# A change to a kernel

A Trainium2 kernel in raw Bass. Each change is traced through the code before it is run; then its result is given, and at the end why.

## The reference

~~~python
import numpy as np
import jax
import jax.numpy as jnp
def _softmax(x, axis=-1):
    return jax.nn.softmax(x, axis=axis)
def _gelu(x):
    return jax.nn.gelu(x, approximate=True)
def _silu(x):
    return jax.nn.silu(x)
def _sigmoid(x):
    return jax.nn.sigmoid(x)
def _layernorm(x, axis=-1, eps=1e-05):
    m = jnp.mean(x, axis=axis, keepdims=True)
    v = jnp.var(x, axis=axis, keepdims=True)
    return (x - m) / jnp.sqrt(v + eps)
def _scatter_add(tgt, idx, src, axis=0):
    return tgt.at[idx].add(src)
def _segment_sum(src, seg, n):
    return jax.ops.segment_sum(src, seg, n)
kernel_name = 'mk_cond_resid_d2_seqx_r8_54c99b'
def setup_inputs(seed: int=0):
    np.random.seed(seed)
    _w = jnp.asarray
    def _rec_inputs():
        import jax
        import jax.numpy as jnp
        _rk = jax.random.key(seed)
        x = -0.0003929 + 0.9999 * jax.random.normal(jax.random.fold_in(_rk, 1), (64, 32, 512), jnp.float32)
        _lenS = 32 - jax.random.randint(jax.random.fold_in(_rk, 7), (64,), 0, max(1, 32 // 4) + 1, jnp.int32)
        _lenS2 = 32 - jax.random.randint(jax.random.fold_in(_rk, 8), (64,), 0, max(1, 32 // 4) + 1, jnp.int32)
        itok_B_8_3872 = jax.random.randint(jax.random.fold_in(_rk, 11), (64,), 8, 3873, jnp.int32)
        itok_B_2_6 = jax.random.randint(jax.random.fold_in(_rk, 12), (64,), 2, 7, jnp.int32)
        return (x, itok_B_8_3872, itok_B_2_6)
    x, itok_B_8_3872, itok_B_2_6 = _rec_inputs()
    def _L0_cond_setup():
        import math
        import jax, jax.numpy as jnp
        import numpy as np
        H, N, B, L = (32, 64, 16, 512)
        DT_MIN, DT_MAX = (0.001, 0.1)
        def _get_kernel(log_dt, C, log_A_real, A_imag, length):
            Cc = C[..., 0] + 1j * C[..., 1]
            dt = jnp.exp(log_dt)
            A = -jnp.exp(log_A_real) + 1j * A_imag
            dtA = A * dt[:, None]
            P = dtA[:, :, None] * jnp.arange(length, dtype=jnp.float32)
            Cs = Cc * (jnp.exp(dtA) - 1.0) / A
            K = 2.0 * jnp.einsum('hn,hnl->hl', Cs, jnp.exp(P)).real
            return K
        key = jax.random.key(seed)
        ks = jax.random.split(key, 6)
        u = jax.random.normal(ks[0], (B, H, L), dtype=jnp.float32)
        length = jax.random.randint(ks[1], (B,), 0, L)
        log_dt = jax.random.uniform(ks[2], (H,), dtype=jnp.float32) * (math.log(DT_MAX) - math.log(DT_MIN)) + math.log(DT_MIN)
        C = jax.random.normal(ks[3], (H, N, 2), dtype=jnp.float32)
        log_A_real = jnp.log(0.5 * jnp.ones((H, N), dtype=jnp.float32))
        A_imag = math.pi * jnp.broadcast_to(jnp.arange(N, dtype=jnp.float32), (H, N))
        D = jax.random.normal(ks[4], (H,), dtype=jnp.float32)
        return {'u': u, 'length': length, 'log_dt': log_dt, 'C': C, 'log_A_real': log_A_real, 'A_imag': A_imag, 'D': D}
    _L0_cond_all = _L0_cond_setup()
    _L0_cond_in = {k: v for k, v in _L0_cond_all.items() if k in ('log_dt', 'C', 'log_A_real', 'A_imag', 'D')}
    del _L0_cond_all
    def _L1_cond_setup():
        import jax, jax.numpy as jnp
        import numpy as np
        B, N, H, F = (4, 64, 512, 1376)
        L, R, RANK = (1, 16, 16)
        SCALE = 0.5
        key = jax.random.key(seed)
        ks = jax.random.split(key, 12)
        nrm = lambda k, shape, fan: jax.random.normal(k, shape, jnp.float32) * fan ** (-0.5)
        inp = {'x': jax.random.normal(ks[0], (B, N, H), jnp.float32), 'W_gate': nrm(ks[1], (F, H), H), 'W_up': nrm(ks[2], (F, H), H), 'W_down': nrm(ks[3], (H, F), F), 'A_gate': nrm(ks[4], (L, R, RANK, H), H), 'B_gate': nrm(ks[5], (L, R, F, RANK), RANK), 'A_up': nrm(ks[6], (L, R, RANK, H), H), 'B_up': nrm(ks[7], (L, R, F, RANK), RANK), 'A_down': nrm(ks[8], (L, R, RANK, F), F), 'B_down': nrm(ks[9], (L, R, H, RANK), RANK), 'lora_indices': jax.random.randint(ks[10], (B,), 0, R), 'layer_idx': 0}
        return inp
    _L1_cond_all = _L1_cond_setup()
    _L1_cond_in = {k: v for k, v in _L1_cond_all.items() if k in ('W_gate', 'W_up', 'W_down', 'A_gate', 'B_gate', 'A_up', 'B_up', 'A_down', 'B_down')}
    del _L1_cond_all
    return {'x': x, 'itok_B_8_3872': itok_B_8_3872, 'itok_B_2_6': itok_B_2_6, 'L0_cond_log_dt': _L0_cond_in['log_dt'], 'L0_cond_C': _L0_cond_in['C'], 'L0_cond_log_A_real': _L0_cond_in['log_A_real'], 'L0_cond_A_imag': _L0_cond_in['A_imag'], 'L0_cond_D': _L0_cond_in['D'], 'L1_cond_W_gate': _L1_cond_in['W_gate'], 'L1_cond_W_up': _L1_cond_in['W_up'], 'L1_cond_W_down': _L1_cond_in['W_down'], 'L1_cond_A_gate': _L1_cond_in['A_gate'], 'L1_cond_B_gate': _L1_cond_in['B_gate'], 'L1_cond_A_up': _L1_cond_in['A_up'], 'L1_cond_B_up': _L1_cond_in['B_up'], 'L1_cond_A_down': _L1_cond_in['A_down'], 'L1_cond_B_down': _L1_cond_in['B_down']}
def reference(x, itok_B_8_3872, itok_B_2_6, L0_cond_log_dt, L0_cond_C, L0_cond_log_A_real, L0_cond_A_imag, L0_cond_D, L1_cond_W_gate, L1_cond_W_up, L1_cond_W_down, L1_cond_A_gate, L1_cond_B_gate, L1_cond_A_up, L1_cond_B_up, L1_cond_A_down, L1_cond_B_down):
    import jax
    import jax.numpy as jnp
    def _L0_cond_ref(u, length, log_dt, C, log_A_real, A_imag, D):
        import math
        import jax, jax.numpy as jnp
        import numpy as np
        H, N, B, L = (32, 64, 16, 512)
        DT_MIN, DT_MAX = (0.001, 0.1)
        def _get_kernel(log_dt, C, log_A_real, A_imag, length):
            Cc = C[..., 0] + 1j * C[..., 1]
            dt = jnp.exp(log_dt)
            A = -jnp.exp(log_A_real) + 1j * A_imag
            dtA = A * dt[:, None]
            P = dtA[:, :, None] * jnp.arange(length, dtype=jnp.float32)
            Cs = Cc * (jnp.exp(dtA) - 1.0) / A
            K = 2.0 * jnp.einsum('hn,hnl->hl', Cs, jnp.exp(P)).real
            return K
        Bq, Hq, Lq = u.shape
        mask = (jnp.arange(Lq) < length[:, None]).astype(u.dtype)
        u_m = u * mask[:, None, :]
        kernel = _get_kernel(log_dt, C, log_A_real, A_imag, Lq)
        n = 2 * Lq
        k_f = jnp.fft.rfft(kernel, n=n)
        u_f = jnp.fft.rfft(u_m, n=n)
        y = jnp.fft.irfft(u_f * k_f, n=n)[..., :Lq]
        y = y + u_m * D[:, None]
        return y * mask[:, None, :]
    def _L1_cond_ref(x, W_gate, W_up, W_down, A_gate, B_gate, A_up, B_up, A_down, B_down, lora_indices, layer_idx):
        import jax, jax.numpy as jnp
        import numpy as np
        B, N, H, F = (4, 64, 512, 1376)
        L, R, RANK = (1, 16, 16)
        SCALE = 0.5
        def lora_add(base, inp, A, B):
            Ab = A[layer_idx][lora_indices]
            Bb = B[layer_idx][lora_indices]
            t = jnp.einsum('bri,bni->bnr', Ab, inp)
            return base + jnp.einsum('bor,bnr->bno', Bb, t) * SCALE
        gate = lora_add(jnp.einsum('bnh,fh->bnf', x, W_gate), x, A_gate, B_gate)
        up = lora_add(jnp.einsum('bnh,fh->bnf', x, W_up), x, A_up, B_up)
        act = jax.nn.silu(gate) * up
        down = lora_add(jnp.einsum('bnf,hf->bnh', act, W_down), act, A_down, B_down)
        return down
    x = x + _L0_cond_ref(x, itok_B_8_3872, L0_cond_log_dt, L0_cond_C, L0_cond_log_A_real, L0_cond_A_imag, L0_cond_D)
    x = x + _L1_cond_ref(x, L1_cond_W_gate, L1_cond_W_up, L1_cond_W_down, L1_cond_A_gate, L1_cond_B_gate, L1_cond_A_up, L1_cond_B_up, L1_cond_A_down, L1_cond_B_down, itok_B_2_6, 0)
    return x
_drawn_inputs = setup_inputs
def setup_inputs(seed=0):
    import zlib
    import numpy as np
    out = dict(_drawn_inputs(seed))
    spreads = {'L0_cond_log_A_real': (-0.6931471824645996, 0.2)}
    factors = {}
    for name, (base, spread) in spreads.items():
        noise = np.random.default_rng([zlib.crc32(name.encode()), seed]).standard_normal(out[name].shape)
        drawn = base * np.exp(spread * noise) if base else spread * noise
        out[name] = jnp.asarray(drawn.astype(out[name].dtype))
    for name, factor in factors.items():
        out[name] = (out[name] * factor).astype(out[name].dtype)
    return out
~~~

## The kernel

This version passes the check below. Parts that the changes do not touch are left out, as marked.

~~~python
from contextlib import ExitStack
import concourse.bass as bass
from concourse import mybir
F32 = mybir.dt.float32
F32R = mybir.dt.float32r
I32 = mybir.dt.int32
ALU = mybir.AluOpType
ACT = mybir.ActivationFunctionType
P = 128
NB, NH, NL = 64, 32, 512
KB = NL // P
NM = 64
NF = 1376
FB = -(-NF // P)
FLAST = NF - (FB - 1) * P
R = 16
BT = 4
NT = NB // BT
LR = BT * R
CH = [(0, 512), (512, 512), (1024, NF - 1024)]
NC = len(CH)
BLK = [(0, 4), (4, 4), (8, 3)]
WG = 2 * NF
BW = WG + NL
# ... lines 25 to 30 stand in the diff
LOG2E, LN2_HI = 1.4426950408889634, 0.693359375
LN2_LO = 0.6931471805599453 - LN2_HI
PI = 3.141592653589793
PI_HI = 3.140625
# ... lines 35 to 41 left out
def program(nc, xT, xr, wgu, wd, atab, btab, prm, lens, idx, out):
    top = ExitStack()
    with top:
        def sem(name):
            return top.enter_context(nc.semaphore(name))
        def sb(scope, name, shape, dt=F32):
            return scope.enter_context(nc.sbuf_tensor(name, shape, dt))
# ... lines 49 to 68 stand in the diff
            lvec = sb(pk, "lvec", [P, PA + PB])
# ... lines 70 to 88 stand in the diff
        xt = sb(top, "xt", [P, KB, P])
        x_hi = sb(top, "x_hi", [P, 2, KB, P], F32R)
        x_lo = sb(top, "x_lo", [P, 2, KB, P], F32R)
        h_act = sb(top, "h_act", [P, 2, 512])
        ht_hi = sb(top, "ht_hi", [P, FB, P], F32R)
        ht_lo = sb(top, "ht_lo", [P, FB, P], F32R)
# ... lines 95 to 98 left out
        td_m = sb(top, "td_m", [P, 2, LR])
        td_hi = sb(top, "td_hi", [P, P], F32R)
        td_lo = sb(top, "td_lo", [P, P], F32R)
        ps_g = [top.enter_context(nc.psum_tensor(f"ps_g{i}", [P, 512], F32)) for i in range(2)]
        ps_u = [top.enter_context(nc.psum_tensor(f"ps_u{i}", [P, 512], F32)) for i in range(2)]
        ps_da = top.enter_context(nc.psum_tensor("ps_da", [P, 512], F32))
# ... lines 105 to 122 stand in the diff
        b_in = [sem("b_in0"), sem("b_in1")]
        bd_in = sem("bd_in")
        b_hi, b_lo = sem("b_hi"), sem("b_lo")
        bd_hi, bd_lo = sem("bd_hi"), sem("bd_lo")
        ad_hi, ad_lo = sem("ad_hi"), sem("ad_lo")
        xt_ok, xhi_ok, xlo_ok = sem("xt_ok"), sem("xhi_ok"), sem("xlo_ok")
        a_ps, tm_ok, thi_ok, tlo_ok = sem("a_ps"), sem("tm_ok"), sem("thi_ok"), sem("tlo_ok")
        g_ps, u_ps, silu_ok, act_ok = sem("g_ps"), sem("u_ps"), sem("silu_ok"), sem("act_ok")
        ht_ps, hthi_ok, htlo_ok = sem("ht_ps"), sem("hthi_ok"), sem("htlo_ok")
        res_ps, res_ok = sem("res_ps"), sem("res_ok")
        down_ps, td_ok, td_ps, tdhi_ok, tdlo_ok = (sem("down_ps"), sem("td_ok"), sem("td_ps"), sem("tdhi_ok"),
                                                   sem("tdlo_ok"))
        y_ps, y_ok, y_out = sem("y_ps"), sem("y_ok"), sem("y_out")
        def wait(eng, s, v):
            if not isinstance(v, int) or v > 0:
                eng.wait_ge(s, v)
# ... lines 139 to 146 left out
        pieces = []
        for kb in range(KB):
            for c in range(NC):
                cols = slice(chunk_col(c, 0), chunk_col(c, 0) + 2 * CH[c][1])
                pieces.append((wgu[kb * P:(kb + 1) * P, cols], w_hi[:, kb, cols], w_lo[:, kb, cols], P, (2 * CH[c][1],)))
        for f0 in range(0, FB - 1, 2):
# ... lines 153 to 203 stand in the diff
            def load_a(a, q, ids):
                wait(sp, ag_ok, 2 * a + q)
                wait(sp, ad_lo, 2 * a + q)
                for b in range(BT):
                    src = atab[bass.ds(ids[b], 1), :, :].rearrange("a p n -> (a p) n")
                    sp.dma_start(a_raw[:, b, :], src).then_inc(a_in, 16)
            def load_b(a, q, c, ids):
                n = NC * (2 * a + q) + c
                wait(sp, b_lo, 2 * n - 2)
                slot, w = (NC * q + c) % 2, 2 * CH[c][1]
                for b in range(BT):
                    src = btab[bass.ds(ids[b], 1), :, chunk_col(c, 0):chunk_col(c, 0) + w].rearrange("a r n -> (a r) n")
                    sp.dma_start(b_raw[b * R:(b + 1) * R, slot, 0:w], src).then_inc(b_in[slot], 16)
            def load_bd(a, q, ids):
                wait(sp, bd_lo, 2 * a + q)
                for b in range(BT):
                    src = btab[bass.ds(ids[b], 1), :, WG:BW].rearrange("a r n -> (a r) n")
                    sp.dma_start(bd_raw[b * R:(b + 1) * R, :], src).then_inc(bd_in, 16)
            def store(a, q):
                t = 2 * a + q
# ... lines 224 to 234 stand in the diff
                load_b(a, q, 2, indices(a, q))
                na, nq = (a, 1) if q == 0 else (a + 1, 0)
                if not last:
                    ids = indices(na, nq)
                    load_b(na, nq, 0, ids)
                if not first:
# ... lines 241 to 247 left out
            sp.wait_ge(y_out, 16 * NT)
        @block.gpsimd
        def _(pool):
            nc.gpsimd.memset(zeros[:, :], 0.0).then_inc(consts, 1)
            nc.gpsimd.iota(lvec[:, 0:PA], pattern=[[PB, PA]], base=0, channel_multiplier=0,
                           allow_small_or_imprecise_dtypes=True).then_inc(consts, 1)
            nc.gpsimd.iota(lvec[:, PA:PA + PB], pattern=[[1, PB]], base=0, channel_multiplier=0,
                           allow_small_or_imprecise_dtypes=True).then_inc(consts, 1)
            for i in range(2):
# ... lines 257 to 262 stand in the diff
                                    pattern=[[-1, P]], channel_multiplier=1).then_inc(ident_s, 1)
            nc.gpsimd.memset(amask[:, :, :], SCALE).then_inc(amask_ok, 1)
            pool.wait_ge(amask_ok, 1)
            for h in range(2):
                v = amask[h * LR:(h + 1) * LR, :, :]
                nc.gpsimd.affine_select(out=v, in_=v, compare_op=ALU.is_ge, fill=0.0, base=0,
                                        pattern=[[0, NH], [-R, BT]], channel_multiplier=1).then_inc(amask_ok, 1)
            pool.wait_ge(amask_ok, 3)
            for h in range(2):
                v = amask[h * LR:(h + 1) * LR, :, :]
                nc.gpsimd.affine_select(out=v, in_=v, compare_op=ALU.is_ge, fill=0.0, base=R - 1,
                                        pattern=[[0, NH], [R, BT]], channel_multiplier=-1).then_inc(amask_ok, 1)
            pool.wait_ge(amask_ok, 5)
            def split_lo(n):
# ... lines 277 to 322 stand in the diff
                    act.wait_ge(k_ps, g - 1)
                nc.scalar.activation(e1[0:NM, s, :, :], ab[0:NM, s, :, :], ACT.Sin, bias=half_pi[0:NM, :],
                                     scale=-1.0).then_inc(trig_done, 1)
                nc.scalar.activation(e1[NM:P, s, :, :], rr[NM:P, s, :, :], ACT.Sin).then_inc(trig_done, 1)
# ... lines 327 to 334 stand in the diff
                if first:
                    act.wait_ge(conv_ps, NH // 2)
                    act.wait_ge(stage_lo, len(pieces))
                else:
                    wait(act, u_ps, NC * (t - 1))
                nc.scalar.copy(x_hi[:, q, :, :], xt[:, :, :]).then_inc(xhi_ok, 1)
            def b_hi_part(a, q, c, up):
                n = NC * (2 * a + q) + c
                slot, w = (NC * q + c) % 2, CH[c][1]
                if up == 0:
                    act.wait_ge(b_in[slot], 16 * BT * (chunk_uses(a, q, c) + 1))
                wait(act, u_ps if up else g_ps, n)
                nc.scalar.copy(b_spl[0:LR, up, 0:w], b_raw[:, slot, up * w:(up + 1) * w]).then_inc(b_hi, 1)
            def body(a, q, first, last):
                t = 2 * a + q
                na, nq = (a, 1) if q == 0 else (a + 1, 0)
                act.wait_ge(tm_ok, t + 1)
                wait(act, u_ps, NC * t)
                for up in range(2):
                    src = t_m[up * LR:(up + 1) * LR, :, :].rearrange("p h b -> p (h b)")
                    nc.scalar.copy(t_hi[0:LR, up, :], src).then_inc(thi_ok, 1)
                    nc.scalar.copy(t_hi[LR:P, up, :], src).then_inc(thi_ok, 1)
                if not first:
                    td_hi_part(t - 1)
                def silu(c):
                    n = NC * t + c
                    act.wait_ge(g_ps, n + 1)
                    wait(act, ht_ps, n - 1)
                    s, w = (NC * q + c) % 2, CH[c][1]
                    nc.scalar.activation(h_act[:, s, 0:w], ps_g[s][:, 0:w], ACT.Silu).then_inc(silu_ok, 1)
                def ht_hi_part(c):
                    act.wait_ge(ht_ps, NC * t + c + 1)
                    if c == 0:
                        wait(act, down_ps, t)
# ... lines 369 to 400 left out
                wait(act, y_out, 16 * t)
# ... lines 402 to 405 left out
            def td_hi_part(t):
                act.wait_ge(td_ps, t + 1)
                wait(act, y_ps, t)
# ... lines 409 to 415 left out
        def _(dve):
            count = [0]
            def step(ins, now=True):
                count[0] += 1
                ins.then_inc(steps, 1)
                if now:
                    dve.wait_ge(steps, count[0])
            def sm(i, n=1):
                return small[:, i:i + n, :]
# ... lines 425 to 438 left out
                step(V.scalar_tensor_tensor(out=sm(o), in0=sm(i0), scalar=s, in1=i1, op0=op0, op1=op1))
            step(V.memset(sgn[0:NM, :], 1.0), False)
            step(V.memset(sgn[NM:P, :], -1.0), False)
            prm_ = lambda i, n=1: prm_sb[:, i:i + n, :]
# ... lines 443 to 450 stand in the diff
            step(V.tensor_scalar(sm(13), sm(12), 1 / PI, MAGIC, ALU.mult, ALU.add))
            step(V.tensor_scalar(sm(13), sm(13), MAGIC, None, ALU.subtract))
            step(V.scalar_tensor_tensor(out=sm(14), in0=sm(13), scalar=-PI_HI, in1=sm(12), op0=ALU.mult, op1=ALU.add))
            step(V.scalar_tensor_tensor(out=sm(14), in0=sm(13), scalar=-PI_LO, in1=sm(14), op0=ALU.mult, op1=ALU.add))
            V.tensor_scalar(sm(15).bitcast(I32), sm(14).bitcast(I32), ABS_BITS, None, ALU.bitwise_and).then_inc(ang_in, 1)
            def phases(g):
                s = g % 2
                hs = slice(g * HG, (g + 1) * HG)
                shape = [P, HG, PA + PB]
                lv = lvec[:, :].unsqueeze(1).broadcast_to(shape)
                dai = small[:, DAI, hs].unsqueeze(2).broadcast_to(shape)
                t_, r_, a_ = th[:, s], rr[:, s], ab[:, s]
                step(V.tensor_tensor(r_, dai, lv, ALU.mult))
                step(V.tensor_scalar(t_, r_, 1 / PI, MAGIC, ALU.mult, ALU.add))
                step(V.tensor_scalar(a_, t_, MAGIC, None, ALU.subtract))
# ... lines 466 to 477 stand in the diff
            dve.wait_ge(ang_out, 2)
            SI, CO, EM = 16, 17, 4
            step(V.tensor_tensor(sm(19), sm(SI), sm(SI), ALU.mult))
            step(V.tensor_scalar(sm(20), sm(19), -2.0, 1.0, ALU.mult, ALU.add))
            step(V.tensor_tensor(sm(20), sm(20), sm(EM), ALU.mult))
            step(V.scalar_tensor_tensor(out=sm(20), in0=sm(19), scalar=-2.0, in1=sm(20), op0=ALU.mult, op1=ALU.add))
# ... lines 484 to 501 left out
            step(V.tensor_tensor(sm(25), sm(25), sm(26), ALU.subtract))
            step(V.tensor_tensor(sm(26), prm_(3), sm(24), ALU.mult), False)
            step(V.tensor_tensor(sm(27), prm_(4), sm(23), ALU.mult))
# ... lines 505 to 525 stand in the diff
                pr = small[:, 25, hs].unsqueeze(2).broadcast_to([P, HG, PA])
                pi_ = small[:, 26, hs].unsqueeze(2).broadcast_to([P, HG, PA])
                step(V.scalar_tensor_tensor(out=g_.bitcast(I32), in0=t_.bitcast(I32), scalar=31, in1=g_.bitcast(I32),
                                            op0=ALU.logical_shift_left, op1=ALU.bitwise_xor))
                dve.wait_ge(trig_done, 4 * g + 4)
                w_ = ab[:, s, :, 0:PA]
                step(V.tensor_tensor(w_, c1[:, :, 0:PA], pr, ALU.mult), False)
                step(V.tensor_tensor(c2, c2, pi_, ALU.mult))
# ... lines 534 to 544 stand in the diff
                dve.wait_ge(um_in[slot], 4 * (pair - slot) + 16)
                V.tensor_tensor(two(um[:, slot, :]), two(um[:, slot, :]), mask_in, ALU.mult).then_inc(um_ready, 1)
            def mask_output(pair, slot, first):
# ... lines 548 to 568 stand in the diff
                t = 2 * a + q
                dve.wait_ge(xhi_ok, t + 1)
                V.tensor_tensor(x_lo[:, q, :, :], xt[:, :, :], x_hi[:, q, :, :].bitcast(F32),
                                ALU.subtract).then_inc(xlo_ok, 1)
            def b_lo_part(a, q, c, up):
                n = NC * (2 * a + q) + c
                slot, w = (NC * q + c) % 2, CH[c][1]
                dve.wait_ge(b_hi, 2 * n + up + 1)
                V.tensor_tensor(b_spl[LR:P, up, 0:w], b_raw[:, slot, up * w:(up + 1) * w],
                                b_spl[0:LR, up, 0:w].bitcast(F32), ALU.subtract).then_inc(b_lo, 1)
# ... lines 579 to 581 left out
            def finish(t):
                dve.wait_ge(y_ps, t + 1)
                dve.wait_ge(res_ok, t + 1)
                V.tensor_tensor(y_sb[:, 0:DA_W], y_sb[:, 0:DA_W], ps_da[:, 0:DA_W], ALU.add).then_inc(y_ok, 1)
                V.tensor_tensor(y_sb[:, DA_W:NL], y_sb[:, DA_W:NL], ps_db[:, 0:DB_W], ALU.add).then_inc(y_ok, 1)
            def body(a, q, first, last):
                t = 2 * a + q
                na, nq = (a, 1) if q == 0 else (a + 1, 0)
                dve.wait_ge(a_ps, t + 1)
                wait(dve, tlo_ok, 4 * t)
# ... lines 592 to 594 left out
                for up in range(2):
                    rows = slice(up * LR, (up + 1) * LR)
                    src = t_m[rows, :, :].rearrange("p h b -> p (h b)")
# ... lines 598 to 602 left out
                def gated(c):
# ... lines 604 to 607 left out
                    V.tensor_tensor(h_act[:, s, 0:w], h_act[:, s, 0:w], ps_u[s][:, 0:w], ALU.mult).then_inc(act_ok, 1)
# ... lines 609 to 622 left out
                V.tensor_tensor(cols(wd_lo), ad, cols(wd_hi).bitcast(F32), ALU.subtract).then_inc(ad_lo, 1)
# ... lines 624 to 645 left out
                wait(dve, td_ps, t)
# ... lines 647 to 657 left out
        def _(pe):
            T = nc.tensor
            pe.wait_ge(amask_ok, 5)
# ... lines 661 to 667 stand in the diff
                    pe.wait_ge(k_ready, g - 1)
                for h in range(HG):
# ... lines 670 to 692 stand in the diff
                pe.wait_ge(xt_ok, t + 1)
                wait(pe, res_ok, t)
                if first:
                    pe.wait_ge(amaskt_ok, 1)
                for kb in range(KB):
                    w = a_gu[:, 2 * kb:2 * kb + 2, :, :].rearrange("p g b r -> p (g b r)")
                    ins = T.matmul(ps_x[0][:, 0:P], w, xt[:, kb, :], start=(kb == 0), stop=(kb == KB - 1))
                ins.then_inc(a_ps, 1)
                def base(c, up):
# ... lines 702 to 705 left out
                    if c == 0 and not up:
                        pe.wait_ge(xlo_ok, t + 1)
                    if not up:
                        wait(pe, act_ok, n - 1)
# ... lines 710 to 723 left out
                def transpose_act(c):
# ... lines 725 to 727 left out
                    pe.wait_ge(act_ok, NC * t + c + 1)
                    if c == 0:
                        pe.wait_ge(tm_ok, t + 1)
                    elif c == 1:
                        wait(pe, tdlo_ok, t)
                    else:
                        pe.wait_ge(htlo_ok, (NC + 1) * t + 2)
# ... lines 735 to 793 left out
def kernel(x, itok_B_8_3872, itok_B_2_6, L0_cond_log_dt, L0_cond_C, L0_cond_log_A_real, L0_cond_A_imag, L0_cond_D,
# ... lines 795 to 799 left out
    xT = np.asarray(x).reshape(NB, NH, KB, P).transpose(3, 1, 2, 0).reshape(P, NH * KB * NB)
    xr = xT.reshape(P, NH // 2, 2 * KB * NB)[::-1].transpose(1, 0, 2).reshape(NH // 2 * P, 2 * KB * NB)
# ... lines 802 to 811 left out
    a_gu = np.stack([a_g, a_u], axis=1).transpose(0, 4, 3, 1, 2).reshape(n_ad, P, KB * 2 * R)
# ... lines 813 to 832 left out
~~~

## The check

Each version is built for the chip and then run in the instruction-level simulator with its race detector on. The run must end, and the outputs must be finite and agree with the reference within bounds. A version can fail by a data race, a semaphore race, a deadlock, NaN or inf, wrong values, a read of memory that it has not written, or a refusal by the build. The simulator fills memory that was never written with NaN and refuses most reads of bytes that still belong to an earlier tile. The race detector takes semaphore waits and drains, with what follows from them, as order. Queue order serves between TensorE's matmuls and transposes, except in the row-tile case below; on another engine it does not order a compute instruction's write after an earlier compute instruction's read, whatever the distance. It also counts as data races, when nothing orders them, two engines on one PSUM bank and 32-partition quadrant, reads included; two matmuls from different row tiles of one tiling mode into one bank and quadrant; and two Pool instructions in which different Q7 cores both read or both write the same 16 partitions, the cores being counted from each operand's start partition. A wait on an engine's compute instruction covers its earlier compute instructions. Most reads of SBUF or PSUM bytes last written under another tensor's name are refused, padding included.

## Change 1, to the kernel above

~~~diff
--- before.py
+++ after.py
@@ -25,6 +25,9 @@
 AW = KB * 2 * R + FB * R
 DA_W = 288
 DB_W = NL - DA_W
+RS = 3
+RC = 4
+PAIRS = NH // 2
 PA, PB = 32, 16
 HG = 8
 NG = NH // HG
@@ -49,20 +52,17 @@
         kpad = nc.dram_tensor("kpad", (NH, P + NL), F32, kind="Internal")
         w_hi = sb(top, "w_hi", [P, KB, WG], F32R)
         w_lo = sb(top, "w_lo", [P, KB, WG], F32R)
-        wd_hi = sb(top, "wd_hi", [P, FB, NL + LR], F32R)
-        wd_lo = sb(top, "wd_lo", [P, FB, NL + LR], F32R)
         x = sb(top, "x", [P, NH, KB, NB])
         ident = sb(top, "ident", [P, P])
         amask = sb(top, "amask", [P, NH, BT])
         amask_t = sb(top, "amask_t", [P, LR])
         idx_sb = sb(top, "idx_sb", [1, NB], I32)
-        pa = ExitStack()
-        th = sb(pa, "th", [P, 2, HG, PA + PB])
-        rr = sb(pa, "rr", [P, 2, HG, PA + PB])
-        ab = sb(pa, "ab", [P, 2, HG, PA + PB])
-        e1 = sb(pa, "e1", [P, 2, HG, PA + PB])
-        e2 = sb(pa, "e2", [P, 2, HG, PA])
         with ExitStack() as pk:
+            th = sb(pk, "th", [P, 2, HG, PA + PB])
+            rr = sb(pk, "rr", [P, 2, HG, PA + PB])
+            ab = sb(pk, "ab", [P, 2, HG, PA + PB])
+            e1 = sb(pk, "e1", [P, 2, HG, PA + PB])
+            e2 = sb(pk, "e2", [P, 2, HG, PA])
             gg = sb(pk, "gg", [P, NG, HG, PA + PB])
             small = sb(pk, "small", [P, 28, NH])
             prm_sb = sb(pk, "prm_sb", [P, N_PRM, NH])
@@ -70,19 +70,21 @@
             sgn = sb(pk, "sgn", [P, 1])
             half_pi = sb(pk, "half_pi", [P, 1])
             zeros = sb(pk, "zeros", [NH, P])
-        um = sb(pa, "um", [P, 4, 2 * KB * NB])
-        cv = sb(pa, "cv", [P, 2, 2 * KB * NB])
-        k_sb = sb(pa, "k_sb", [PA, NG, HG, PB])
-        len_i = sb(pa, "len_i", [P, NB], I32)
-        len_f = sb(pa, "len_f", [P, NB])
-        lcol = sb(pa, "lcol", [P, 2, KB])
-        lmask = sb(pa, "lmask", [P, 2, KB, NB])
-        toep = sb(pa, "toep", [P, 2, 2, NL])
-        stage = sb(pa, "stage", [P, 2, 2 * 512])
-        pa.close()
+            k_sb = sb(pk, "k_sb", [PA, NG, HG, PB])
+        wd_hi = sb(top, "wd_hi", [P, FB, NL + LR], F32R)
+        wd_lo = sb(top, "wd_lo", [P, FB, NL + LR], F32R)
+        with ExitStack() as pa:
+            stage = sb(pa, "stage", [P, RS, 2 * 512])
+            toep = sb(pa, "toep", [P, RC, 2, NL])
+            um = sb(pa, "um", [P, RC, 2 * KB * NB])
+            cv = sb(pa, "cv", [P, 2, 2 * KB * NB])
+            len_i = sb(pa, "len_i", [P, NB], I32)
+            len_f = sb(pa, "len_f", [P, NB])
+            lcol = sb(pa, "lcol", [P, 2, KB])
+            lmask = sb(pa, "lmask", [P, 2, KB, NB])
+        a_gu = sb(top, "a_gu", [P, KB * 2, BT, R])
+        a_raw = sb(top, "a_raw", [P, BT, AW])
         b_raw = sb(top, "b_raw", [LR, 2, 2 * 512])
-        a_raw = sb(top, "a_raw", [P, BT, AW])
-        a_gu = sb(top, "a_gu", [P, KB * 2, BT, R])
         bd_raw = sb(top, "bd_raw", [LR, NL])
         b_spl = sb(top, "b_spl", [P, 2, 512], F32R)
         bd_spl = sb(top, "bd_spl", [P, NL], F32R)
@@ -105,18 +107,19 @@
         ps_db = top.enter_context(nc.psum_tensor("ps_db", [P, 512], F32))
         ps_x = [top.enter_context(nc.psum_tensor(f"ps_x{i}", [P, 512], F32)) for i in range(2)]
         ps_k = [ps_da, ps_db]
-        ps_c = [ps_g[0], ps_g[1]]
+        ps_c = [ps_g[0], ps_g[1], ps_u[0], ps_u[1]]
         prm_in, len_in, x_in, idx_in = sem("prm_in"), sem("len_in"), sem("x_in"), sem("idx_in")
-        stage_in = [sem("stage_in0"), sem("stage_in1")]
+        stage_in = [sem(f"stage_in{i}") for i in range(RS)]
         stage_hi, stage_lo = sem("stage_hi"), sem("stage_lo")
         consts, ident_s, amask_ok, amask_ps, amaskt_ok = (sem("consts"), sem("ident_s"), sem("amask_ok"), sem("amask_ps"),
                                                  sem("amaskt_ok"))
+        dar_ok = sem("dar_ok")
         steps = sem("steps")
         logmag, mag_done, trig_in, trig_done = sem("logmag"), sem("mag_done"), sem("trig_in"), sem("trig_done")
         ang_in, ang_out, tab_ready = sem("ang_in"), sem("ang_out"), sem("tab_ready")
         k_ps, k_ready, k_out, zero_out = sem("k_ps"), sem("k_ready"), sem("k_out"), sem("zero_out")
-        toep_in = [sem("toep_in0"), sem("toep_in1")]
-        um_in = [sem(f"um_in{i}") for i in range(4)]
+        toep_in = [sem(f"toep_in{i}") for i in range(RC)]
+        um_in = [sem(f"um_in{i}") for i in range(RC)]
         um_ready, conv_ps, conv_sb, x1_ready = sem("um_ready"), sem("conv_ps"), sem("conv_sb"), sem("x1_ready")
         a_in = sem("a_in")
         ag_ok = sem("ag_ok")
@@ -153,51 +156,83 @@
             pieces.append((wd[f0 * P:(f0 + 2) * P, :].rearrange("(g p) n -> p g n", p=P),
                            wd_hi[:, f0:f0 + 2, 0:NL], wd_lo[:, f0:f0 + 2, 0:NL], P, (2, NL)))
         pieces.append((wd[(FB - 1) * P:NF, :], wd_hi[0:FLAST, FB - 1, 0:NL], wd_lo[0:FLAST, FB - 1, 0:NL], FLAST, (NL,)))
+        NP_GU = KB * NC
         def staged(n):
             shape = pieces[n][4]
             size = shape[0] * (shape[1] if len(shape) > 1 else 1)
-            v = stage[0:pieces[n][3], n % 2, 0:size]
+            v = stage[0:pieces[n][3], n % RS, 0:size]
             return v.rearrange("p (g n) -> p g n", g=2) if len(shape) > 1 else v
+        DT, NAR, DAR, DAI = 8, 9, 10, 11
         block = top.enter_context(nc.Block())
         @block.sync
         def _(sp):
             def load_piece(n):
-                wait(sp, stage_lo, n - 1)
-                sp.dma_start(staged(n), pieces[n][0]).then_inc(stage_in[n % 2], 16)
+                wait(sp, stage_lo, n - RS + 1)
+                sp.dma_start(staged(n), pieces[n][0]).then_inc(stage_in[n % RS], 16)
+            def load_x(g):
+                hs = slice(g * HG, (g + 1) * HG)
+                w = HG * KB * NB
+                sp.dma_start(x[:, hs, :, :].rearrange("p h k b -> p (h k b)"),
+                             xT[:, g * w:(g + 1) * w]).then_inc(x_in, 16)
+            def store_taps(g):
+                sp.wait_ge(k_ready, g + 1)
+                dst = bass.AP(tensor=kpad, offset=g * HG * (P + NL) + P, ap=[[PB, PA], [P + NL, HG], [1, PB]])
+                sp.dma_start(dst, k_sb[:, g, :, :]).then_inc(k_out, 16)
+            def load_toep(pair, slot, group, first):
+                sp.wait_ge(k_out, 16 * (group + 1))
+                if not first:
+                    sp.wait_ge(conv_ps, pair - RC + 1)
+                src = bass.AP(tensor=kpad, offset=pair * (2 * (P + NL)) + 1, ap=[[1, P], [P + NL, 2], [1, NL]])
+                sp.dma_start(toep[:, slot, :, :], src).then_inc(toep_in[slot], 16)
+            def load_um(pair, slot, first):
+                if not first:
+                    sp.wait_ge(conv_ps, pair - RC + 1)
+                sp.dma_start(um[:, slot, :], xr[bass.ds(pair * P, P), :]).then_inc(um_in[slot], 16)
             sp.dma_start(prm_sb[:, :, :], prm.rearrange("p (a h) -> p a h", a=N_PRM)).then_inc(prm_in, 16)
+            load_piece(0)
+            load_piece(1)
             sp.dma_start(len_i[:, :], lens.partition_broadcast(P)).then_inc(len_in, 16)
             sp.dma_start(idx_sb[0:1, :], idx.partition_broadcast(1)).then_inc(idx_in, 16)
             sp.wait_ge(consts, 1)
             sp.dma_start(kpad.ap()[:, 0:P], zeros[:, :]).then_inc(zero_out, 16)
-            for n in range(2):
+            load_piece(2)
+            load_um(0, 0, True)
+            load_um(1, 1, True)
+            load_piece(3)
+            load_x(0)
+            load_piece(4)
+            load_um(2, 2, True)
+            load_um(3, 3, True)
+            load_piece(5)
+            load_x(1)
+            for n in range(6, 10):
                 load_piece(n)
-            sp.dma_start(x[:, :, :, :].rearrange("p h k b -> p (h k b)"), xT).then_inc(x_in, 16)
-            for n in range(2, 6):
+            store_taps(0)
+            load_piece(10)
+            sp.wait_ge(zero_out, 16)
+            for pair in range(RC):
+                load_toep(pair, pair, 0, True)
+            load_piece(11)
+            store_taps(1)
+            load_x(2)
+            for pair in range(RC, 2 * RC):
+                if pair == RC + 1:
+                    store_taps(2)
+                if pair == RC + 2:
+                    load_x(3)
+                if pair == RC + 3:
+                    store_taps(3)
+                load_toep(pair, pair % RC, 1, False)
+                load_um(pair, pair % RC, False)
+            for n in range(12, 15):
+                sp.wait_ge(k_out, 16 * NG)
                 load_piece(n)
-            for g in range(NG):
-                for n in range(3 * g + 6, 3 * g + 9):
-                    load_piece(n)
-                sp.wait_ge(k_ready, g + 1)
-                dst = bass.AP(tensor=kpad, offset=g * HG * (P + NL) + P, ap=[[PB, PA], [P + NL, HG], [1, PB]])
-                sp.dma_start(dst, k_sb[:, g, :, :]).then_inc(k_out, 16)
-            sp.wait_ge(zero_out, 16)
-            sp.wait_ge(k_out, 16 * NG)
-            def load_toep(pair, slot, first):
-                if not first:
-                    sp.wait_ge(conv_ps, pair - 1)
-                src = bass.AP(tensor=kpad, offset=pair * (2 * (P + NL)) + 1, ap=[[1, P], [P + NL, 2], [1, NL]])
-                sp.dma_start(toep[:, slot, :, :], src).then_inc(toep_in[slot], 16)
-            def load_um(pair, slot, first):
-                if not first:
-                    sp.wait_ge(conv_ps, pair - 3)
-                sp.dma_start(um[:, slot, :], xr[bass.ds(pair * P, P), :]).then_inc(um_in[slot], 16)
-            for pair in range(4):
-                load_toep(pair, pair % 2, pair < 2)
-                load_um(pair, pair, True)
-            with sp.Fori(1, NH // 8) as j:
-                for i in range(4):
-                    load_toep(4 * j + i, i % 2, False)
-                    load_um(4 * j + i, i, False)
+            for g in range(2, NG):
+                for i in range(RC):
+                    load_toep(RC * g + i, i, g, False)
+                    load_um(RC * g + i, i, False)
+                    if g == 2 and i < 3:
+                        load_piece(15 + i)
             def indices(a, q):
                 return [sp.value_load(idx_sb[0:1, bass.ds((2 * a + q) * BT + b, 1)], min_val=0, max_val=15)
                         for b in range(BT)]
@@ -224,11 +259,11 @@
                 sp.wait_ge(y_ok, 2 * t + 2)
                 sp.dma_start(out[bass.ds(t * P, P), :], y_sb[:, :]).then_inc(y_out, 16)
             sp.wait_ge(idx_in, 16)
-            sp.wait_ge(k_ps, NG)
-            sp.wait_ge(k_out, 16 * NG)
+            sp.wait_ge(stage_lo, len(pieces))
             ids0 = indices(0, 0)
             load_a(0, 0, ids0)
             load_b(0, 0, 0, ids0)
+            sp.wait_ge(conv_ps, PAIRS)
             load_b(0, 0, 1, ids0)
             load_bd(0, 0, ids0)
             def body(a, q, first, last):
@@ -257,6 +292,12 @@
                 nc.gpsimd.iota(lcol[:, i, :], pattern=[[P, KB]], base=(P - 1, 0)[i], channel_multiplier=(-1, 1)[i],
                                allow_small_or_imprecise_dtypes=True).then_inc(consts, 1)
             nc.gpsimd.memset(half_pi[:, :], PI / 2).then_inc(consts, 1)
+            pool.wait_ge(consts, 6)
+            pool.wait_ge(dar_ok, 1)
+            for g in range(NG):
+                shape = [P, HG, PA + PB]
+                nc.gpsimd.tensor_tensor(gg[:, g], small[:, DAR, g * HG:(g + 1) * HG].unsqueeze(2).broadcast_to(shape),
+                                        lvec[:, :].unsqueeze(1).broadcast_to(shape), ALU.mult).then_inc(logmag, 1)
             nc.gpsimd.memset(ident[:, :], 0.0).then_inc(ident_s, 1)
             pool.wait_ge(ident_s, 1)
             nc.gpsimd.affine_select(out=ident[:, :], in_=ident[:, :], compare_op=ALU.not_equal, fill=1.0, base=0,
@@ -277,46 +318,43 @@
                 pool.wait_ge(stage_hi, n + 1)
                 nc.gpsimd.tensor_tensor(pieces[n][2], staged(n), pieces[n][1].bitcast(F32),
                                         ALU.subtract).then_inc(stage_lo, 1)
-            for n in range(len(pieces)):
-                split_lo(n)
             def add_conv(pair, slot):
                 pool.wait_ge(conv_sb, pair + 1)
                 v = x[:, bass.ds(2 * pair, 2), :, :].rearrange("p h k b -> p (h k b)")
                 nc.gpsimd.tensor_tensor(v, v, cv[:, slot, :], ALU.add).then_inc(x1_ready, 1)
-            with pool.Fori(0, NH // 4) as j:
-                add_conv(2 * j, 0)
-                add_conv(2 * j + 1, 1)
+            for n in range(NP_GU):
+                split_lo(n)
+            for pair in range(PAIRS - 1):
+                if pair % HG // 2 == 0:
+                    pool.wait_ge(x_in, 16 * (2 * pair // HG + 1))
+                add_conv(pair, pair % 2)
+                if 3 <= pair < 3 + len(pieces) - NP_GU:
+                    split_lo(NP_GU + pair - 3)
+            def pack_a(a, q):
+                t = 2 * a + q
+                wait(pool, a_ps, t)
+                pool.wait_ge(a_in, 16 * BT * (t + 1))
+                src = a_raw[:, :, 0:KB * 2 * R].rearrange("p b (k r) -> p k b r", r=R)
+                nc.gpsimd.tensor_copy(a_gu[:, :, :, :], src).then_inc(ag_ok, 1)
             def tokens(a, q):
                 t = 2 * a + q
-                wait(pool, res_ps, t)
-                wait(pool, xlo_ok, t)
-                wait(pool, a_ps, t)
-                pool.wait_ge(a_in, 16 * BT * (t + 1))
-                pool.wait_ge(x1_ready, NH // 2)
+                pool.wait_ge(res_ps, t)
+                pool.wait_ge(xlo_ok, t)
                 nc.gpsimd.tensor_copy(xt[:, :, :].rearrange("p k (h b) -> p k h b", b=BT),
                                       x[:, :, :, bass.ds(t * BT, BT)].rearrange("p h k b -> p k h b")).then_inc(xt_ok, 1)
-                src = a_raw[:, :, 0:KB * 2 * R].rearrange("p b (k r) -> p k b r", r=R)
-                nc.gpsimd.tensor_copy(a_gu[:, :, :, :], src).then_inc(ag_ok, 1)
-            tokens(0, 0)
+            pack_a(0, 0)
             def body(a, q, first, last):
+                na, nq = (a, 1) if q == 0 else (a + 1, 0)
                 if not last:
-                    tokens(*((a, 1) if q == 0 else (a + 1, 0)))
+                    tokens(na, nq)
+                    pack_a(na, nq)
             tiles(pool, body)
         @block.scalar
         def _(act):
             def split_hi(n):
-                act.wait_ge(stage_in[n % 2], 16 * (n // 2 + 1))
+                act.wait_ge(stage_in[n % RS], 16 * (n // RS + 1))
                 nc.scalar.copy(pieces[n][1], staged(n)).then_inc(stage_hi, 1)
-            act.wait_ge(consts, 6)
-            act.wait_ge(ang_in, 1)
-            nc.scalar.activation(small[:, 16, :], small[:, 14, :], ACT.Sin).then_inc(ang_out, 1)
-            nc.scalar.activation(small[:, 17, :], small[:, 15, :], ACT.Sin, bias=half_pi[:, :],
-                                 scale=-1.0).then_inc(ang_out, 1)
-            act.wait_ge(logmag, NG)
-            nc.scalar.activation(gg[:, :, :, :], gg[:, :, :, :], ACT.Exp).then_inc(mag_done, 1)
-            for n in range(2):
-                split_hi(n)
-            for g in range(NG):
+            def trig(g):
                 s = g % 2
                 act.wait_ge(trig_in, g + 1)
                 if g >= 2:
@@ -327,8 +365,24 @@
                 nc.scalar.activation(e2[0:NM, s, :, :], rr[0:NM, s, :, 0:PA], ACT.Sin).then_inc(trig_done, 1)
                 nc.scalar.activation(e2[NM:P, s, :, :], ab[NM:P, s, :, 0:PA], ACT.Sin, bias=half_pi[NM:P, :],
                                      scale=-1.0).then_inc(trig_done, 1)
-                for n in range(4 * g + 2, 4 * g + 6):
+            split_hi(0)
+            split_hi(1)
+            act.wait_ge(consts, 6)
+            act.wait_ge(logmag, NG)
+            nc.scalar.activation(gg[:, :, :, :], gg[:, :, :, :], ACT.Exp).then_inc(mag_done, 1)
+            act.wait_ge(ang_in, 1)
+            nc.scalar.activation(small[:, 16, :], small[:, 14, :], ACT.Sin).then_inc(ang_out, 1)
+            nc.scalar.activation(small[:, 17, :], small[:, 15, :], ACT.Sin, bias=half_pi[:, :],
+                                 scale=-1.0).then_inc(ang_out, 1)
+            first_piece = [2, 8, 9, 10, NP_GU]
+            for g in range(NG):
+                trig(g)
+                for n in range(first_piece[g], first_piece[g + 1]):
                     split_hi(n)
+            act.wait_ge(k_ready, NG)
+            act.wait_ge(k_out, 16 * NG)
+            for n in range(NP_GU, len(pieces)):
+                split_hi(n)
             def x_hi_part(a, q, first):
                 t = 2 * a + q
                 act.wait_ge(xt_ok, t + 1)
@@ -443,8 +497,8 @@
             dve.wait_ge(prm_in, 16)
             q_, s_ = exp_parts(prm_(0, 2), 0, 2)
             step(V.scalar_tensor_tensor(out=sm(8, 2), in0=q_, scalar=1.0, in1=s_, op0=ALU.add, op1=ALU.mult))
-            DT, NAR, DAR, DAI = 8, 9, 10, 11
             step(V.scalar_tensor_tensor(out=sm(DAR), in0=sm(NAR), scalar=-1.0, in1=sm(DT), op0=ALU.mult, op1=ALU.mult))
+            V.nop().then_inc(dar_ok, 1)
             step(V.tensor_tensor(sm(DAI), prm_(2), sm(DT), ALU.mult))
             dve.wait_ge(consts, 6)
             step(V.tensor_scalar(sm(12), sm(DAI), 0.5, None, ALU.mult))
@@ -466,12 +520,7 @@
                 step(V.scalar_tensor_tensor(out=r_, in0=a_, scalar=-PI_HI, in1=r_, op0=ALU.mult, op1=ALU.add))
                 step(V.scalar_tensor_tensor(out=r_, in0=a_, scalar=-PI_LO, in1=r_, op0=ALU.mult, op1=ALU.add))
                 V.tensor_scalar(a_.bitcast(I32), r_.bitcast(I32), ABS_BITS, None, ALU.bitwise_and).then_inc(trig_in, 1)
-            for g in range(NG):
-                shape = [P, HG, PA + PB]
-                V.tensor_tensor(gg[:, g], small[:, DAR, g * HG:(g + 1) * HG].unsqueeze(2).broadcast_to(shape),
-                                lvec[:, :].unsqueeze(1).broadcast_to(shape), ALU.mult).then_inc(logmag, 1)
             phases(0)
-            phases(1)
             q_, s_ = exp_parts(sm(DAR), 0, 1)
             step(V.tensor_tensor(sm(4), q_, s_, ALU.mult))
             step(V.scalar_tensor_tensor(out=sm(4), in0=s_, scalar=-1.0, in1=sm(4), op0=ALU.add, op1=ALU.add))
@@ -505,21 +554,12 @@
             step(V.tensor_tensor(sm(26), sm(26), sm(27), ALU.add))
             step(V.tensor_scalar(sm(25), sm(25), sgn[:, :], 2.0, ALU.mult, ALU.mult))
             step(V.tensor_scalar(sm(26), sm(26), -2.0, None, ALU.mult))
-            dve.wait_ge(len_in, 16)
-            step(V.tensor_copy(len_f[:, :], len_i[:, :]))
-            for i in range(2):
-                for kb in range(KB):
-                    step(V.tensor_scalar(lmask[:, i, kb, :], len_f[:, :], lcol[:, i, kb:kb + 1], None, ALU.is_gt), False)
-            dve.wait_ge(steps, count[0])
-            mask_in, mask_out = (lmask[:, i, :, :].rearrange("p k b -> p (k b)").unsqueeze(1).broadcast_to([P, 2, KB * NB])
-                                 for i in range(2))
             def taps(g):
                 dve.wait_ge(k_ps, g + 1)
                 step(V.tensor_copy(k_sb[:, g, :, :], ps_k[g % 2][0:PA, 0:HG * PB].rearrange("a (h b) -> a h b", b=PB)))
                 V.tensor_tensor(k_sb[0:1, g, :, 0], k_sb[0:1, g, :, 0], prm_sb[0:1, 5, g * HG:(g + 1) * HG],
                                 ALU.add).then_inc(k_ready, 1)
-            dve.wait_ge(mag_done, 1)
-            for g in range(NG):
+            def tables(g):
                 s = g % 2
                 hs = slice(g * HG, (g + 1) * HG)
                 t_, g_, c1, c2 = th[:, s], gg[:, g], e1[:, s], e2[:, s]
@@ -534,11 +574,6 @@
                 step(V.tensor_tensor(c2, c2, w_, ALU.add))
                 V.tensor_tensor(c2, c2, g_[:, :, 0:PA], ALU.mult).then_inc(tab_ready, 1)
                 V.tensor_tensor(c1[:, :, PA:], c1[:, :, PA:], g_[:, :, PA:], ALU.mult).then_inc(tab_ready, 1)
-                if g + 2 < NG:
-                    phases(g + 2)
-                if g > 0:
-                    taps(g - 1)
-            taps(NG - 1)
             def two(v):
                 return v.rearrange("p (h n) -> p h n", h=2)
             def mask_input(pair, slot):
@@ -548,21 +583,51 @@
                 dve.wait_ge(conv_ps, pair + 1)
                 if not first:
                     dve.wait_ge(x1_ready, pair - 1)
-                V.tensor_tensor(two(cv[:, slot, :]), two(ps_c[slot][:, :]), mask_out, ALU.mult).then_inc(conv_sb, 1)
-            dve.wait_ge(x_in, 16)
+                V.tensor_tensor(two(cv[:, slot % 2, :]), two(ps_c[slot][:, :]), mask_out, ALU.mult).then_inc(conv_sb, 1)
+            dve.wait_ge(mag_done, 1)
+            tables(0)
+            phases(1)
+            dve.wait_ge(len_in, 16)
+            step(V.tensor_copy(len_f[:, :], len_i[:, :]))
+            for i in range(2):
+                for kb in range(KB):
+                    step(V.tensor_scalar(lmask[:, i, kb, :], len_f[:, :], lcol[:, i, kb:kb + 1], None, ALU.is_gt), False)
+            dve.wait_ge(steps, count[0])
+            mask_in, mask_out = (lmask[:, i, :, :].rearrange("p k b -> p (k b)").unsqueeze(1).broadcast_to([P, 2, KB * NB])
+                                 for i in range(2))
+            taps(0)
+            phases(2)
+            tables(1)
             mask_input(0, 0)
             mask_input(1, 1)
-            for pair in range(4):
-                mask_input(pair + 2, (pair + 2) % 4)
-                mask_output(pair, pair % 2, pair < 2)
-            with dve.Fori(1, NH // 8 - 1) as j:
+            taps(1)
+            phases(3)
+            mask_input(2, 2)
+            tables(2)
+            mask_input(3, 3)
+            mask_output(0, 0, True)
+            taps(2)
+            tables(3)
+            mask_output(1, 1, True)
+            taps(3)
+            mask_output(2, 0, False)
+            mask_input(4, 0)
+            mask_output(3, 1, False)
+            mask_input(5, 1)
+            with dve.Fori(1, NG - 1) as j:
                 for i in range(4):
+                    mask_output(4 * j + i, i, False)
                     mask_input(4 * j + i + 2, (i + 2) % 4)
-                    mask_output(4 * j + i, i % 2, False)
-            for pair in range(NH // 2 - 4, NH // 2):
-                if pair + 2 < NH // 2:
+            for pair in range(PAIRS - 4, PAIRS):
+                mask_output(pair, pair % 4, False)
+                if pair + 2 < PAIRS:
                     mask_input(pair + 2, (pair + 2) % 4)
-                mask_output(pair, pair % 2, False)
+            dve.wait_ge(conv_sb, PAIRS)
+            v = x[:, NH - 2:NH, :, :].rearrange("p h k b -> p (h k b)")
+            V.tensor_tensor(v, v, cv[:, (PAIRS - 1) % 2, :], ALU.add).then_inc(x1_ready, 1)
+            dve.wait_ge(x1_ready, PAIRS)
+            V.tensor_copy(xt[:, :, :].rearrange("p k (h b) -> p k h b", b=BT),
+                          x[:, :, :, 0:BT].rearrange("p h k b -> p k h b")).then_inc(xt_ok, 1)
             dve.wait_ge(amask_ps, 1)
             V.tensor_copy(amask_t[:, :], ps_x[0][:, 0:LR]).then_inc(amaskt_ok, 1)
             def x_lo_part(a, q, first):
@@ -661,7 +726,7 @@
             pe.wait_ge(ident_s, 2)
             T.transpose(ps_x[0][:, 0:LR], amask[0:LR, :, :].rearrange("p h b -> p (h b)"),
                         ident[0:LR, 0:LR]).then_inc(amask_ps, 1)
-            for g in range(NG):
+            def taps(g):
                 s = g % 2
                 pe.wait_ge(tab_ready, 2 * g + 2)
                 if g >= 2:
@@ -670,23 +735,28 @@
                     last = T.matmul(ps_k[s][0:PA, h * PB:(h + 1) * PB], e2[:, s, h, :], e1[:, s, h, PA:PA + PB],
                                     start=True, stop=True)
                 last.then_inc(k_ps, 1)
-            def conv(pair, slot, um_slot, first):
-                pe.wait_ge(toep_in[slot], 8 * (pair - slot) + 16)
+            def conv(pair, slot, first):
+                pe.wait_ge(toep_in[slot], 4 * (pair - slot) + 16)
                 pe.wait_ge(um_ready, pair + 1)
                 if not first:
-                    pe.wait_ge(conv_sb, pair - 1)
+                    pe.wait_ge(conv_sb, pair - RC + 1)
                 for h in range(2):
                     at = h * KB * NB
                     for d in range(KB):
                         n = (KB - d) * NB
                         last = T.matmul(ps_c[slot][:, at + d * NB:at + KB * NB], toep[:, slot, h, d * P:(d + 1) * P],
-                                        um[:, um_slot, at:at + n], start=(d == 0), stop=(d == KB - 1))
+                                        um[:, slot, at:at + n], start=(d == 0), stop=(d == KB - 1))
                 last.then_inc(conv_ps, 1)
-            for pair in range(4):
-                conv(pair, pair % 2, pair, pair < 2)
-            with pe.Fori(1, NH // 8) as j:
-                for i in range(4):
-                    conv(4 * j + i, i % 2, i, False)
+            taps(0)
+            taps(1)
+            for pair in range(3):
+                conv(pair, pair, True)
+            taps(2)
+            conv(3, 3, True)
+            taps(3)
+            with pe.Fori(1, NG) as j:
+                for i in range(RC):
+                    conv(RC * j + i, i, False)
             def body(a, q, first, last):
                 t = 2 * a + q
                 pe.wait_ge(ag_ok, t + 1)
~~~

### Trace

1. Hunks in order.
   - Constants `RS = 3`, `RC = 4`, `PAIRS = 16` are added.
   - Allocation: `th`, `rr`, `ab`, `e1`, `e2` and `k_sb` join `pk`. `wd_hi`/`wd_lo` now lie over `pk`. A new `pa` holds `stage`(3), `toep`(4), `um`, `cv` and masks, and `a_gu`, `a_raw`, `b_raw` and later tensors lie over it.
   - `ps_c` grows to four banks; `dar_ok` is added, `stage_in` has 3 semaphores and `toep_in` 4.
   - SP: interleaved loads; `x` comes in four `load_x` DMAs, all on `x_in`.
   - Pool: makes `gg`; `add_conv` covers pairs 0..14 with piece splits between them; `pack_a` is separated.
   - ACT: reordered splits.
   - DVE: `tables`/`taps`/masks interleaved, the last pair's add and the first `xt`.
   - PE: `taps` interleaved with four-slot `conv`.

2. `wd` over `pk`. `pk` holds about 27.6 KB per partition and the two `wd` tensors 50,688 B, so only `wd` overlaps it. Who still uses `pk` when `wd` is written? ACT runs `act.wait_ge(k_ready, NG)` and `act.wait_ge(k_out, 16 * NG)` before piece 12. `k_ready` 4 follows `taps(3)`, hence the last tables, the PE reads of `e1`/`e2` and the trig work. `k_out` 64 closes the `k_sb` DMAs; SP had waited `zero_out` before the later stores, which closes `zeros`. Ordered.

3. Tile buffers over `pa`. `stage` is 12,288 B. `a_gu` (2048) plus `a_raw` (4864) end at 6912, and `b_raw` slot 0 ends at 11,008, all within `stage`. SP waits `stage_lo` 18 before `load_a` and `load_b(…, 0, …)`. Slot 1 reaches 15,104, inside `toep`, and `sp.wait_ge(conv_ps, PAIRS)` stands before it. ACT's `x_hi` waits `conv_ps` 16 and `stage_lo` 18. These are covered.

4. `gg` on Pool. Does the nop signal too early? The `step(...)` that writes `sm(DAR)` already waits `steps` to its own count, so the write is complete when the nop issues. That disposes of the Trainium skill's warning, on its PSUM page, that a nop's increment does not show completion of earlier engine work. `consts` 6 covers `lvec` across the Q7 cores. Both inputs are SBUF, as Pool needs.

5. Stage ring and deadlock. There are 12 + 6 = 18 pieces. `load_piece(n)` waits `stage_lo` n-2: piece 3 waits 1, piece 9 waits 7, piece 17 waits 15. ACT splits 0, 1, then 2..7 after `trig(0)`, 8 after `trig(1)`, 9 after `trig(2)`, 10 and 11 after `trig(3)`. SP's `store_taps(0)` needs `tables(0)` and PE's `taps(0)`. Piece 11 needs `stage_lo` 9, so split 8, after `trig(1)`, whose inputs come from `phases(1)`. Pool reaches `add_conv` after split 11, and splits 12..17 after pairs 3..8. DVE's `mask_output(2, …)` waits `x1_ready` 1, which Pool gives after split 11; ACT reaches that without DVE's later steps. PE's `conv(3)` needs `um_ready` 4, given before `taps(2)`. No cycle appears.

6. Convolution slots. PE runs `conv(pair, pair, True)` for 0, 1, 2 and then `conv(3, 3, True)`, writing `ps_c[0]`..`ps_c[3]`. DVE reads `ps_c[slot]` in `mask_output`. Calls: `(0, 0)`, `(1, 1)`, then `mask_output(2, 0, False)` and `mask_output(3, 1, False)`. Pair 2's result lies in `ps_c[2]` = `ps_u[0]`, but the call reads `ps_c[0]`, which is pair 0's. Likewise pair 3 reads pair 1's. Heads 4..7 receive the convolutions of heads 0..3: finite and wrong. In the loop, `mask_output(4 * j + i, i, False)` uses 0..3 correctly.

7. Does that misread also race with PE? `conv(4)` writes `ps_c[0]` after `um_ready` 5, given by `mask_input(4, 0)`, which DVE issues after `mask_output(2, 0, …)`. A wait on an engine's compute instruction covers its earlier compute instructions, so there is no bank conflict; `conv(5)` is guarded by `mask_input(5, 1)` in the same manner.

8. `x` loads. The old code loaded `x` by one DMA and DVE ran `dve.wait_ge(x_in, 16)`; that wait is gone. Each new DMA covers 8 heads, that is 4 pairs, and adds 16. Pool guards with `if pair % HG // 2 == 0: pool.wait_ge(x_in, 16 * (2 * pair // HG + 1))`. Python evaluates `%` and `//` left to right, so the test is `(pair % 8) // 2 == 0`: true at pairs 0, 1, 8, 9. The values are 16, 16, 48, 48.
   - Pair 4 touches heads 8 and 9, written by `load_x(1)`. Needed: 32. Known: 16.
   - Pair 8 has 48, which matches group 2.
   - Pair 12 touches heads 24 and 25, written by `load_x(3)`. Needed: 64. No wait for 64 exists in any printed line.
   - DVE's pair-15 add on `x[:, NH - 2:NH]` has no `x_in` wait either.

9. Could something else order `load_x(3)` before pair 12? SP issues it and goes on to `load_toep`/`load_um`, pieces 12..17 and tile loads without waiting `x_in`. Pool's other waits are `dar_ok`, `conv_sb`, `stage_hi` and its own counts, whose chains lead to other DMAs' semaphores. The Trainium skill's DMA page says completion is not FIFO per issuing engine, so a later DMA's full count proves nothing about `load_x(3)`. The read-modify-write of heads 24..31 is therefore unordered with the DMA write, on every schedule; heads 8..15 likewise at pairs 4..7.

10. The value 16 at pair 0 has its own weakness. `load_x(0)` and `load_x(1)` may be in flight together, since SP does not wait `x_in` between them. The same DMA page warns that two DMAs on one semaphore can jointly fill the count. So the wait may be met by mixed increments, if nothing before it orders the two loads. This is a second ordering fault, dependent on how the detector treats partial counts.

11. Remaining: `x1_ready` gets Pool's 15 and DVE's 1. The last intermediate wait is 14, before DVE's increment, and the final wait is for all 16. `toep_in` at pair 4, slot 0 waits 4*4+16 = 32, its second load. `load_toep` reads only its own pair's rows: the largest relative index is 1+127+640+511 = 1279, below 1280.

12. Weighing. Three faults remain: the unordered accesses to `x` behind `load_x(1)` and `load_x(3)`, the shared `x_in` count, and pairs 2 and 3 reading the wrong bank. The wrong values would be seen only at the final comparison, while the missing wait is met by the race detector during the run and does not depend on timing. The forecast is a data race on `x`; the mixed `x_in` count, then wrong values, are the next likeliest reports.

Verdict before the run: it fails with a data race (chance of passing: 2 in 100).

### Result

The version gave wrong values.

~~~text
output 0 (64, 32, 512): relative error 5.256e-01 (under 2e-2 is asked for); farthest at (16, 4, 438): -41.6654052734375 for 4.790352821350098
~~~

## Trying a fix

Step 6 found it. The farthest element, (16, 4, 438), lies in head 4, hence in pair 2, for which mask_output(2, 0, False) reads pair 0's bank; mask_output(3, 1, False) repeats the slip for heads 6 and 7. Each needs its four-bank slot.

~~~diff
--- before.py
+++ after.py
@@ -611,7 +611,7 @@
             mask_output(1, 1, True)
             taps(3)
-            mask_output(2, 0, False)
+            mask_output(2, 2, False)
             mask_input(4, 0)
-            mask_output(3, 1, False)
+            mask_output(3, 3, False)
             mask_input(5, 1)
             with dve.Fori(1, NG - 1) as j:
~~~

Pairs 2 and 3 now read ps_c[2] and ps_c[3], while slot % 2 keeps their cv slots 0 and 1. conv(6) and conv(7) wait conv_sb 3 and 4, after those reads. No count or space changes. The loads of x reported no race; later toep loads over the same engines likely order them. A smaller numerical fault hidden by this large error is the remaining risk. Chance of passing: 91 in 100.

The patched version passed the check.

The pass confirms that the two slot arguments were the fault behind the wrong values; the patched version was not run on a chip. The patch cures the fault and gives up nothing of the change: the four banks and the interleaving stay. The pass does not show what orders the loads of `x`; the patch leaves the waits on `x_in` at pairs 0, 1, 8 and 9. A wait for 64 at pair 12 would make the order plain there, since 64 is the full count of all four loads. A wait for 32 at pair 4 would not do so alone, because `load_x(2)` counts on the same semaphore; a semaphore for each load would.

## Why change 1 failed

The deciding rule comes from the code: the bank that `mask_output` reads must be the one that `conv` wrote for the same pair. Before the change `ps_c` had two banks, and `pair % 2` named the slot on both sides. No wait can help, since the reads are well ordered but aimed at the wrong banks; a chip would give the same wrong heads.

The trace in hindsight. Step 6 was right, but step 12 counted three faults where there was one, and ranked the real one below a race. Step 9 claimed the accesses to `x` unordered "on every schedule", and the runs named no race.

Step 9 read the Trainium skill's DMA page too widely. A later DMA on fewer engines proves nothing about the other engines of an earlier one on all 16, but the page also says that each engine's increment lands only after every earlier write from that engine. `load_x` and the toep loads each span 128 partitions, hence all 16 engines. SP issues `load_x(1)` before pair 4's toep load and `load_x(3)` before pair 12's, and the order reaches Pool through `toep_in`, `conv_ps` and `conv_sb`. The same chain covers DVE's add for pair 15.

The same page rule also answers step 10. The count cannot be mixed as that step says, and it is not a second ordering fault: `load_x(0)` and `load_x(1)` are both issued before piece 11's load, which also spans 128 partitions, and Pool reaches the wait for 16 only after split 11, so both increments have landed by then. That the detector follows this chain is likely from its silence, not shown. The bank fault was certain by arithmetic.

To carry over. When a ring of buffers grows, compare the slot of every consumer call, in a loop or unrolled by hand, with its producer's. Rank a misindexed read that is certain from the printed code above a race whose absence may follow from the order of DMA completions.
